# A change to a kernel

A Trainium2 kernel in raw Bass. Each change is traced through the code before it is run; then its result is given, and at the end why.

## The inputs

From the reference program:

~~~python
kernel_name = 'mk_gnn_ffn_d1_gnn_r8_68f33d'
~~~

The reference program's inputs, by name, type and shape:

~~~text
x: float32 [6250, 256]
src: int32 [106250]
dst: int32 [106250]
edge_weight: float32 [106250]
L0_gnn_W: float32 [256, 256]
L0_gnn_a1: float32 [256, 1]
L0_gnn_a2: float32 [256, 1]
L0_ffn_W_fx: float32 [256, 512]
L0_ffn_b_fx: float32 [512]
L0_ffn_W_x: float32 [256, 512]
L0_ffn_b_x: float32 [512]
L0_ffn_W_slice: float32 [64, 64]
L0_ffn_b_slice: float32 [64]
L0_ffn_W_q: float32 [64, 64]
L0_ffn_W_k: float32 [64, 64]
L0_ffn_W_v: float32 [64, 64]
L0_ffn_W_out: float32 [512, 256]
L0_ffn_b_out: float32 [256]
L0_ffn_temperature: float32 [1, 8, 1, 1]
~~~

## The kernel

This version passes the check below. Parts that the changes do not touch are left out, as marked.

~~~python
import numpy as np
from contextlib import ExitStack
import concourse.bass as bass
from concourse import mybir
F32 = mybir.dt.float32
BF16 = mybir.dt.bfloat16
I32 = mybir.dt.int32
U8 = mybir.dt.uint8
ALU = mybir.AluOpType
ACT = mybir.ActivationFunctionType
AX = mybir.AxisListType
P = 128
N = 6250
F = 256
E = 106250
NB = -(-N // P)
TAIL = N - (NB - 1) * P
ECOL = E // P
EREST = E - ECOL * P
EC = 832
TQ = 19
T = NB * TQ
OV = -(-(E // P + NB) // 2) * 2
PB = TQ * P + P
LL = NB * PB + OV * P + (EC - ECOL) * P
GC = 32
HC = GC // 2
NG = EC // GC
GS = GC + 1
VB = 2 * NB
G0 = 2
assert NG % 2 == 0 and (NG - G0) * 2 == NB - 1
UG = (5, 10, 15, TQ)
BF = 5
AH = 9
H = 8
G = 64
D = 64
HG = H * G
NP2 = H // 2
GW = F + 1
U = 8
Q = 7
assert NB % Q == 0
EPS = 1e-5
SCALE = float(D) ** -0.5
ds = bass.ds
class Chain:
    def __init__(self, eng, sem):
        self.eng, self.sem, self.n, self.loop, self.per = eng, sem, 0, 0, 0
    def __call__(self, ins):
        ins.then_inc(self.sem, 1)
        self.n += 1
        self.eng.wait_ge(self.sem, self.loop + self.n)
        return self
    def enter(self, i, first, per):
        self.loop = (i - first) * per
    def leave(self, count, per):
        self.loop = 0
        self.n += (count - 1) * per
def build(nc, x, src, dst, ew, W, a1, a2, W_fx, b_fx, W_x, b_x, W_slice, b_slice, W_q, W_k, W_v,
          W_out, b_out, temp, out, gtab, srt, ovs):
    with ExitStack() as ctx:
        def sb(name, shape, dt=F32):
            return ctx.enter_context(nc.sbuf_tensor(name, shape, dt))
        def sem(name):
            return ctx.enter_context(nc.semaphore(name))
        bank = [ctx.enter_context(nc.psum_tensor(f"bank{i}", [P, 512], F32)) for i in range(8)]
        res = sb("res", [P, NB, F])
        big = sb("big", [P, 4 * NB * P])
        swt = big[:, :].rearrange("p (c n) -> p c n", c=4)
        accf = big[:, 0:NB * GW]
        srec = sb("srec", [P, 2, T])
        rows_t = sb("rows", [P, TQ * GW])
        rows = rows_t[:, :].rearrange("p (u w) -> p u w", w=GW)
        S_t = sb("S", [P, TQ * P])
        S = S_t[:, :].rearrange("p (u r) -> p u r", r=P)
        class Carve:
            def __init__(self, t, at, end):
                self.t, self.at, self.end = t, at, end
            def __call__(self, n, dt=F32):
                v = self.t[:, self.at:self.at + n]
                self.at += n
                assert self.at <= self.end
                return v if dt == F32 else v.bitcast(dt)
        carve = Carve(big, NB * GW, 4 * NB * P)
        rowi = carve(EC, I32)
        coli = carve(EC, I32)
# ... lines 89 to 97 left out
        zeros = carve(LL // P)
        cnt, ntf, ctf, base = carve(NB), carve(NB), carve(NB), carve(NB)
        nti = carve(NB, I32)
        first = carve(NB)
        limit = carve(NB)
        jump = carve(NB)
        st6 = carve(6 * NB).rearrange("p (b s) -> p b s", s=6)
        mean = carve(NB)
        var, lnv, rstd, nmr, nwt = carve(NB), carve(NB), carve(NB), carve(NB), carve(NB)
        carve = Carve(rows_t, 0, TQ * GW)
        mask = carve(EC // 4, U8)
        onesb = carve(EC // 2, BF16)
        lower = carve(P)
        lowerb = carve(P // 2, BF16)
        iotab = carve(P // 2, BF16)
        iota1 = carve(P)
        carve = Carve(big, 0, NB * GW)
        hot_s = [carve(HC * P).rearrange("p (j s) -> p j s", s=P) for k in range(2)]
        hot_v = [carve(HC * VB).rearrange("p (j v b) -> p j v b", v=2, b=NB) for k in range(2)]
        GSB = -(-NB * GS // 2)
        flags = [carve(GSB, BF16)[:, 0:NB * GS] for k in range(2)]
        flags3 = [t.rearrange("p (b j) -> p b j", j=GS) for t in flags]
        reset = carve(GSB, BF16)[:, 0:NB * GS]
        run = carve(GSB, BF16)[:, 0:NB * GS]
        run3 = run.rearrange("p (b j) -> p b j", j=GS)
        buckets = carve(NB * GC // 2, BF16).rearrange("p (b j) -> p b j", j=GC)
        prod = carve(NB * GC // 2, BF16).rearrange("p (b j) -> p b j", j=GC)
        cntp = [carve(NB, BF16) for k in range(2)]
        runs = [carve(P)[0:VB, :] for k in range(2)]
        firstc = carve(1)
        over = carve(1)
        oneb = carve(1, BF16)[:, 0:1]
        carve = Carve(rows_t, 0, TQ * GW)
        offi = carve(OV, I32)
        iota_t = carve(OV)
        ge = carve(OV)
        orec = carve(2)
        oreci = carve(1, I32)
        oidx = carve(1, I32)
        olo = carve(2, I32)
        olof = carve(1)
        orow = carve(GW)
        oS = carve(P)
        carve = Carve(S_t, 0, TQ * P)
        Wg = carve(2 * GW).rearrange("p (k w) -> p k w", k=2)
        Gt = carve(2 * GW).rearrange("p (k w) -> p k w", k=2)
        a2b = carve(F)
        xn1 = carve(2 * F).rearrange("p (k f) -> p k f", k=2)
        xT1 = carve(2 * F).rearrange("p (k f) -> p k f", k=2)
        carve = Carve(rows_t, 0, TQ * GW)
        Wfx = carve(2 * HG).rearrange("p (k n) -> p k n", k=2)
        Wo = carve(NP2 * F).rearrange("p (c f) -> p c f", f=F)
        Pm = carve(NP2 * F).rearrange("p (c f) -> p c f", f=F)
        bfx = carve(HG)[0:1, :]
        nbT = carve(HG)[0:1, :]
        bob = carve(F)[0:G, :]
        W3 = carve(3 * P).rearrange("p (i n) -> p i n", n=P)
        carve = Carve(S_t, 0, TQ * P)
        stg = carve(2 * HG).rearrange("p (k n) -> p k n", k=2)
        ot = carve(2 * F).rearrange("p (k f) -> p k f", k=2)
        iota = sb("iota", [P, P])
        iotap = sb("iotap", [P, 1])
        ident = sb("ident", [P, P])
        ones = sb("ones", [P, P])
        valid = sb("valid", [P, NB])
        padf = sb("padf", [P, 1])
        a1b = sb("a1b", [P, F])
        Wxs = sb("Wxs", [P, 2, HG])
        bxs = sb("bxs", [1, HG])
        zrow = sb("zrow", [1, P])
        Ws2 = sb("Ws2", [P, P])
        tb = sb("tb", [P, H])
        bsr = sb("bsr", [1, G])
        bxc = sb("bxc", [P, NP2])
        Wxr = srec[:, :, :].rearrange("p t k -> p (t k)")[:, 0:1024].rearrange("p (k m f) -> p k m f", k=2, m=2)
        WxT = rows_t[:, 2048:2048 + 1024].rearrange("p (c f) -> p c f", f=F)
        novi = sb("novi", [1, 1], I32)
        slowi = sb("slowi", [1, 1], I32)
        idx = sb("idx", [VB, 2], I32)
        ctcol = sb("ctcol", [NB, 1])
        part = sb("part", [P, Q])
        sm = sb("sm", [P, 2, 4])
        hm = sb("hm", [P, 3, H])
        RI, ZD, ZA, EX, LG, LD, VA, LV, RS, NW, NM = range(11)
# ... lines 182 to 184 left out
        def col(n):
            return bc[:, n:n + 1]
        ring_s = sb("ring_s", [P, 2, U], I32)
        ring_r = sb("ring_r", [P, 2, U])
# ... lines 189 to 191 left out
        lof = sb("lof", [P, 2, TQ])
        ovr = sb("ovr", [P, 2, GW])
        ag = sb("ag", [P, GW])
        xn = sb("xn", [P, F])
        xT = sb("xT", [P, F])
# ... lines 197 to 200 left out
        def pairs(t, n=P):
            return t.rearrange("p (c n) -> p c n", n=n)
        MnT = S_t[:, 0:2 * HG].rearrange("p (k n) -> p k n", k=2)
        Mn = S_t[:, 2 * HG:4 * HG].rearrange("p (c f) -> p c f", f=F)
        tokc = pairs(S_t[:, 4 * HG:4 * HG + F], G)
        srf = srec[:, :, :].rearrange("p k t -> p (k t)")
        tokd = pairs(srf[:, 0:HG])
# ... lines 208 to 229 left out
        s_stage = sem("s_stage")
        s_scat = [sem(f"s_scat{k}") for k in range(2)]
        s_pack = sem("s_pack")
        s_flag = sem("s_flag")
        s_base = sem("s_base")
        s_bs = sem("s_bs")
        s_cp = sem("s_cp")
        s_tot = sem("s_tot")
        s_idx0 = sem("s_idx0")
        s_hs = sem("s_hs")
        s_hv = sem("s_hv")
        s_put = sem("s_put")
        s_out = sem("s_out")
        s_run = sem("s_run")
        s_long = sem("s_long")
        s_longt = sem("s_longt")
        s_slow = sem("s_slow")
        s_gen = sem("s_gen")
        s_srec0 = sem("s_srec0")
# ... lines 249 to 276 left out
        s_gx = sem("s_gx")
        s_gt = sem("s_gt")
        s_gd = [sem(f"s_gd{k}") for k in range(2)]
# ... lines 280 to 299 left out
        s_M = sem("s_M")
# ... lines 301 to 322 left out
        LAST = NB - 1
        block = ctx.enter_context(nc.Block())
        @block.sync
        def _(sp):
# ... lines 327 to 336 left out
            for d, s in wloads:
                sp.dma_start(d, s).then_inc(s_w, 16)
            sp.dma_start(res[:, 0:LAST, :], x[0:LAST * P, :].rearrange("(b p) f -> p b f", p=P)).then_inc(s_x, 16)
            sp.dma_start(res[0:TAIL, LAST, :], x[LAST * P:N, :]).then_inc(s_x, 16)
            def store_g(b, k):
                sp.wait_ge(s_gt, b + 1)
                sp.dma_start(gtab[ds(b * P, P), :], Gt[:, k, :]).then_inc(s_gd[k], 16)
            with sp.Fori(0, NB // 2) as i:
                for k in range(2):
# ... lines 346 to 348 left out
            slow = sp.to_reg(sp.value_load(slowi[0:1, 0:1], min_val=0, max_val=1))
            sp.wait_ge(s_run, 16 * NG)
            with sp.If_ne(slow, 0):
                for k in range(2):
# ... lines 353 to 355 left out
            def lists(lo, hi, sem):
                for k in range(2):
                    sp.dma_start(srec[:, k, lo * TQ:hi * TQ].rearrange("p (b t) -> p b t", t=TQ),
                                 srt[k * LL + lo * PB:k * LL + hi * PB, :].rearrange("(b q) o -> b (q o)", q=PB)[:, 0:TQ * P]
                                 .rearrange("b (p t) -> p b t", t=TQ)).then_inc(sem, 16)
# ... lines 361 to 373 left out
            def load_ov(b, k, start=False):
                if not start:
                    sp.wait_ge(s_ev, b - 1)
                sp.dma_start(ovr[:, k, :], ovs[:, ds(b, 1), :].rearrange("p o w -> p (o w)")).then_inc(s_ov[k], 16)
# ... lines 378 to 391 left out
            def store_o(b, k, n=P):
                sp.wait_ge(s_os, b + 1)
                sp.dma_start(out[ds(b * P, n), :], ot[0:n, k, :]).then_inc(s_od[k], 16)
# ... lines 395 to 401 left out
        def _(pool):
# ... lines 403 to 413 left out
            def values(g, k):
                pool.wait_ge(s_flag, g + 1)
                for h in range(2):
                    if not (isinstance(g, int) and g == 0):
                        pool.wait_ge(s_put, g * 2 + h - 1)
                    for i, t in enumerate((packf, ewf)):
                        m = pool.tensor_tensor(hot_v[h][:, :, i, :],
                                               flags3[k][:, :, 1 + h * HC:1 + (h + 1) * HC].rearrange("p b j -> p j b"),
                                               t[:, ds(g * GC + h * HC, HC)].unsqueeze(2).broadcast_to([P, HC, NB]), ALU.mult)
                    m.then_inc(s_hv, 1)
            def send(g, k):
                if isinstance(g, int) and g == 0:
                    pool.wait_ge(s_zdma, 32)
                else:
                    pool.wait_ge(s_run, g * 16)
                pool.wait_ge(s_idx0, g + 1)
                pool.wait_ge(s_out, g + 1)
                pool.sem_inc(s_tick, 1)
                pool.indirect_dma_start(
                    srt[:, :], bass.IndirectOffsetOnAxis(ap=idx[:, k:k + 1], axis=0), runs[k], None).then_inc(s_run, 16)
# ... lines 434 to 460 left out
            with pool.If_ne(slow, 0):
# ... lines 462 to 465 left out
                with pool.Fori(1, EC // (2 * U)) as i:
                    for k in range(2):
                        scatter(i, k)
            pool.wait_ge(s_gd[0], 16 * (NB // 2 + 1))
            pool.wait_ge(s_gd[1], 16 * (NB // 2))
            with pool.If_ne(slow, 0):
                pool.wait_ge(s_nov, 1)
# ... lines 473 to 482 left out
            def gather(b, k, start=False):
                pool.wait_ge(s_idx, b + 1)
                for lo, hi in zip((0,) + UG, UG):
                    if not start:
                        pool.wait_ge(s_seg, b * TQ - TQ + hi)
                        pool.sem_inc(s_tick, 1)
                    for u in range(lo, hi):
                        pool.indirect_dma_start(
                            rows[:, u, :], None, gtab[:, :],
                            bass.IndirectOffsetOnAxis(ap=ring_i[:, k, u:u + 1], axis=0)).then_inc(s_row[u], 16)
            gather(0, 0, True)
            gather(1, 1)
            with pool.Fori(1, NB // 2) as i:
                for k in range(2):
                    gather(i * 2 + k, k)
            gather(LAST, 0)
        @block.vector
        def _(dve):
            step = Chain(dve, s_dve)
            v = nc.vector
            v.memset(rowi[:, ECOL:EC], NB * P)
            v.memset(coli[:, ECOL:EC], 0)
            v.memset(ewf[:, ECOL:EC], 0.0).then_inc(s_clear, 1)
            v.memset(zeros, 0.0).then_inc(s_clear, 1)
            v.memset(res[:, LAST, :], 0.0).then_inc(s_clear, 1)
            v.memset(Ws2[:, :], 0.0).then_inc(s_zero, 1)
            v.memset(zrow[:, :], 0.0).then_inc(s_zs, 1)
            v.memset(reset, 1.0)
            step(v.memset(oneb, 1.0))
            v.memset(reset.rearrange("p (b j) -> p b j", j=GS)[:, :, 0:1], 0.0)
            dve.wait_ge(s_const, 7)
            v.tensor_scalar(ident[:, :], iota[:, :], iotap[:, 0:1], None, ALU.is_equal)
            v.tensor_scalar(lower, iota[:, :], iotap[:, 0:1], None, ALU.is_gt)
            v.tensor_scalar(lowerb, iota[:, :], iotap[:, 0:1], None, ALU.is_gt)
            step(v.tensor_copy(iotab, iota[:, :]))
# ... lines 518 to 523 left out
            step(v.tensor_scalar(padf[:, :], iotap[:, :], float(TAIL), None, ALU.is_ge))
            step(v.tensor_scalar(valid[:, LAST:NB], padf[:, :], -1.0, 1.0, ALU.mult, ALU.add))
            dve.wait_ge(s_edge, 96)
            step(v.tensor_scalar(sloti, rowi, 7, None, ALU.logical_shift_right))
            step(v.tensor_scalar(tmpi, rowi, P - 1, None, ALU.bitwise_and))
            step(v.tensor_copy(hif, sloti))
            step(v.tensor_copy(hib, sloti))
            step(v.scalar_tensor_tensor(tmpi, coli, 7, tmpi, ALU.logical_shift_left, ALU.bitwise_or))
            v.tensor_copy(packf, tmpi).then_inc(s_pack, 1)
            def flag(g, k):
                if not (isinstance(g, int) and g < 2):
                    dve.wait_ge(s_hv, g * 2 - 2)
                v.tensor_tensor(flags3[k][:, :, 1:GS],
                                hib[:, ds(g * GC, GC)].unsqueeze(1).broadcast_to([P, NB, GC]),
                                buckets, ALU.is_equal).then_inc(s_flag, 1)
            def rank(g, k):
                start = isinstance(g, int) and g == 0
                dve.wait_ge(s_bs, g + 1)
                step(v.tensor_tensor_scan(run, reset, flags[k], 0.0, ALU.mult, ALU.add))
                if not (isinstance(g, int) and g < 2):
                    dve.wait_ge(s_tot, g - 1)
                v.tensor_tensor(cntp[k][:, :].rearrange("p (v b) -> p v b", v=2),
                                run3[:, :, GC:GS].rearrange("p b o -> p o b").broadcast_to([P, 2, NB]),
                                flags3[k][:, :, 0:1].rearrange("p b o -> p o b").broadcast_to([P, 2, NB]),
                                ALU.subtract).then_inc(s_cp, 1)
                step(v.tensor_tensor(prod, run3[:, :, 1:GS], flags3[k][:, :, 1:GS], ALU.mult))
                step(v.tensor_reduce(rankf[:, ds(g * GC, GC)], prod.rearrange("p b j -> p j b"), AX.X, ALU.add))
                for h in range(2):
                    if not start:
                        dve.wait_ge(s_put, g * 2 + h - 1)
                    v.tensor_tensor(hot_s[h],
                                    rankf[:, ds(g * GC + h * HC, HC)].unsqueeze(2).broadcast_to([P, HC, P]),
                                    iota1.unsqueeze(1).broadcast_to([P, HC, P]), ALU.is_equal).then_inc(s_hs, 1)
            def place(g, k, last=False):
                dve.wait_ge(s_tot, g + 1)
                if last:
                    return
                if not (isinstance(g, int) and g == 0):
                    dve.wait_ge(s_run, g * 16)
                v.tensor_scalar(idx[:, 1 - k:2 - k], bank[2][0:VB, 0:1], float(TQ * P), firstc[0:VB, :],
                                ALU.min, ALU.add).then_inc(s_idx0, 1)
            flag(0, 0)
            flag(1, 1)
            rank(0, 0)
            place(0, 0)
            flag(2, 0)
            rank(1, 1)
            place(1, 1)
            dve.wait_ge(s_w, 16 * len(wloads))
            for k in range(2):
                step(v.tensor_tensor_reduce(xn1[:, k, :], Wg[:, k, 0:F], a2b, 1.0, 0.0, ALU.mult, ALU.add,
                                            accum_out=Wg[:, k, F:GW]))
            step(v.tensor_scalar(tb[:, :], tb[:, :], 0.1, 5.0, ALU.max, ALU.min))
            step(v.reciprocal(tb[:, :], tb[:, :]))
            dve.wait_ge(s_wxs, 1)
            tbc = tb[:, :].unsqueeze(2)
            for k in range(2):
# ... lines 581 to 589 left out
            def stats(b, view):
                return v.bn_stats(st6[:, ds(b, 1), :].rearrange("p o s -> p (o s)"), view)
            def norm_stats():
                v.tensor_tensor(mean[:, :], st6[:, :, 1], st6[:, :, 4], ALU.add)
# ... lines 594 to 607 left out
                for q in range(Q):
                    stats(i * Q + q, res[:, ds(i * Q + q, 1), :].rearrange("p o f -> p (o f)"))
            step(v.tensor_copy(part[:, 0:1], iota[:, 0:1]))
            norm_stats()
            def gate(b, k, first):
                dve.wait_ge(s_gx, b + 1)
                step(v.tensor_scalar(sm[:, k, 1:2], sm[:, k, 0:1], 1.0, None, ALU.add))
                if not first:
                    dve.wait_ge(s_gd[k], (b - k) * 8)
                step(v.reciprocal(Gt[:, k, F:GW], sm[:, k, 1:2]))
                v.tensor_scalar(Gt[:, k, 0:F], bank[3 + k][:, 0:F], Gt[:, k, F:GW], None,
                                ALU.mult).then_inc(s_gt, 1)
            def both(g, k, i, last=False):
                if not last:
                    flag(g + 1, 1 - k)
                rank(g, k)
                place(g, k, last)
                if i is not None:
                    for j in range(2):
                        gate(i * 2 - 2 + j, j, isinstance(i, int) and i == 1)
            both(G0, 0, None)
            both(G0 + 1, 1, 1)
            n0 = step.n
            with dve.Fori(1, (NG - G0) // 2 - 1) as i:
                step.enter(i, 1, 2 * (2 * 2 + 3))
                for k in range(2):
                    both(i * 2 + (G0 + k), k, i * 2 + k)
            assert step.n - n0 == 2 * (2 * 2 + 3)
            step.leave((NG - G0) // 2 - 2, 2 * (2 * 2 + 3))
            both(NG - 2, 0, NG - 2 - G0)
            both(NG - 1, 1, NG - 1 - G0, True)
            step(v.tensor_reduce(part[:, 0:1], rankf, AX.X, ALU.max))
            step(v.tensor_scalar(part[:, 1:2], part[:, 0:1], float(P), None, ALU.is_gt))
            step(v.tensor_scalar(part[0:VB, 2:3], bank[2][0:VB, 0:1], float(TQ * P), None, ALU.is_gt))
            v.tensor_tensor(part[0:VB, 1:2], part[0:VB, 1:2], part[0:VB, 2:3], ALU.max).then_inc(s_long, 1)
            dve.wait_ge(s_longt, 1)
            step(v.tensor_reduce(part[0:1, 3:4], bank[0][0:1, 0:P], AX.X, ALU.max))
            v.tensor_copy(slowi[:, :], part[0:1, 3:4]).then_inc(s_slow, 1)
            dve.wait_ge(s_slow, 1)
            slow = dve.to_reg(dve.value_load(slowi[0:1, 0:1], min_val=0, max_val=1))
            for j in range(2):
                gate(NB - 3 + j, j, False)
            gate(LAST, 0, False)
            with dve.If_ne(slow, 0):
                gstep = Chain(dve, s_gen)
                dve.wait_ge(s_run, 16 * NG)
                v.memset(accf, 0.0)
                gstep(v.memset(slotf[:, 0:ECOL], 0.0))
                with dve.Fori(0, NB // Q) as i:
                    gstep.enter(i, 0, Q + 1)
                    for q in range(Q):
                        gstep(v.tensor_scalar(scan, hif, iota[:, ds(i * Q + q, 1)], 0.0, ALU.is_equal, ALU.add,
                                              accum_out=part[:, q:q + 1]))
                    gstep(v.tensor_copy(cnt[:, ds(i * Q, Q)], part[:, :]))
                gstep.leave(NB // Q, Q + 1)
                dve.sem_inc(s_cnt, 1)
                gstep(v.tensor_scalar(first[:, :], iota[:, 0:NB], float(PB), None, ALU.mult))
                gstep(v.tensor_scalar(limit[:, :], first[:, :], float(TQ * P), None, ALU.add))
                dve.wait_ge(s_pre, 1)
                gstep(v.tensor_scalar(ntf[:, :], bank[0][:, 64:64 + NB], float(-TQ * P), 0.0, ALU.add, ALU.max))
                gstep(v.tensor_scalar(nti[:, :], ntf[:, :], float(P - 1), None, ALU.add))
                gstep(v.tensor_scalar(nti[:, :], nti[:, :], 7, None, ALU.logical_shift_right))
# ... lines 670 to 675 left out
                gstep(v.tensor_scalar(base[:, :], base[:, :], -1.0, None, ALU.add))
                v.tensor_scalar(novi[:, :], ctf[0:1, NB - 1:NB], 1.0, None, ALU.max).then_inc(s_nov, 1)
                dve.wait_ge(s_nov, 1)
                with dve.Fori(0, NB) as b:
                    gstep.enter(b, 0, 6)
                    gstep(v.tensor_scalar(mask[:, :], hif, iota[:, ds(b, 1)], None, ALU.is_equal))
                    gstep(v.tensor_tensor_scan(scan, onesb[:, :], mask[:, :], base[:, ds(b, 1)], ALU.mult, ALU.add))
# ... lines 683 to 689 left out
            with dve.If_ne(slow, 0):
# ... lines 691 to 708 left out
                with dve.Fori(0, nov) as t:
# ... lines 710 to 719 left out
                    dve.wait_ge(s_oseg, t + 1)
                    v.tensor_tensor(accf[:, ds(off, GW)], accf[:, ds(off, GW)], bank[0][:, 0:GW], ALU.add).then_inc(s_oadd, 1)
                    dve.wait_ge(s_oadd, t + 2)
            step(v.tensor_copy(part[:, :], iota[:, 0:Q]))
            v.tensor_copy(var[:, 0:Q], part[:, :]).then_inc(s_ovd, 1)
            dve.wait_ge(s_srec0, 32)
            def decode(b, k):
                r = pki[:, :]
                step(v.tensor_copy(r, srec[:, 0, ds(b * TQ, TQ)]))
                step(v.tensor_scalar(loi[:, :], r, P - 1, None, ALU.bitwise_and))
                v.tensor_copy(lof[:, k, :], loi[:, :])
                v.tensor_scalar(ring_i[:, k, :], r, 7, None, ALU.logical_shift_right).then_inc(s_idx, 1)
                dve.wait_ge(s_idx, b + 1)
            def select(b, k, lo, hi, start=False):
                for u in range(lo, hi):
                    if not start:
                        dve.wait_ge(s_seg, b * TQ - TQ + u + 1)
                    v.tensor_scalar(S[:, u, :], iota[:, :], lof[:, k, u:u + 1], srec[:, 1, ds(b * TQ + u, 1)],
                                    ALU.is_equal, ALU.mult).then_inc(s_S, 1)
            def feat(b):
                return res[:, ds(b, 1), :].rearrange("p o f -> p (o f)")
            def take(b, k, last):
                dve.wait_ge(s_seg, b * TQ + TQ)
                dve.wait_ge(s_ov[k], (b - k) * 8 + 16)
                v.tensor_tensor(ag[:, :], bank[k][:, 0:GW], ovr[:, k, :], ALU.add).then_inc(s_ev, 1)
                dve.wait_ge(s_ev, b + 1)
                if last:
                    step(v.tensor_tensor(ag[:, F:GW], ag[:, F:GW], padf[:, :], ALU.add))
            def gnn(b):
# ... lines 749 to 753 left out
                dve.wait_ge(s_l1, b * 2 + 2)
                v.scalar_tensor_tensor(col(LD), col(ZD), 0.0, col(LG), ALU.max, ALU.add).then_inc(s_l2, 1)
                dve.wait_ge(s_rel, b + 1)
                step(v.tensor_tensor(pos[:, :], pos[:, :], feat(b), ALU.add))
# ... lines 758 to 770 left out
            def heads(t):
                return t.rearrange("p (h g) -> p h g", g=G)
            def softmax(b, start=False):
                dve.wait_ge(s_lm, b + 1)
                step(v.tensor_reduce(hm[:, 0, :], heads(bank[4][:, :]), AX.X, ALU.max))
                v.tensor_tensor(heads(lg[:, :]), heads(bank[4][:, :]),
                                hm[:, 0, :].unsqueeze(2).broadcast_to([P, H, G]), ALU.subtract).then_inc(s_ls, 1)
                dve.wait_ge(s_le, b + 1)
                step(v.tensor_reduce(hm[:, 1, :], heads(lg[:, :]), AX.X, ALU.add))
                step(v.reciprocal(hm[:, 2, :], hm[:, 1, :]))
                if not start:
                    dve.wait_ge(s_M, b)
                v.tensor_tensor(heads(sw[:, :]), heads(lg[:, :]),
                                hm[:, 2, :].unsqueeze(2).broadcast_to([P, H, G]), ALU.mult).then_inc(s_sw, 1)
            def main(b, k, left, start=False):
                if left >= 1:
                    select(b + 1, 1 - k, AH, TQ)
                take(b, k, left == 0)
                if left >= 2:
                    decode(b + 2, k)
                gnn(b)
                if left >= 2:
                    select(b + 2, k, 0, AH)
                if left == 0:
                    v.memset(W3[:, :, :], 0.0).then_inc(s_w3z, 1)
                softmax(b, start)
# ... lines 797 to 799 left out
            select(1, 1, 0, AH)
            n0 = step.n
            main(0, 0, 2, True)
            main(1, 1, 2)
            per = step.n - n0
            dve.wait_ge(s_srec1, 32)
            with dve.Fori(1, NB // 2 - 1) as i:
                step.enter(i, 1, per)
                for k in range(2):
                    main(i * 2 + k, k, 2)
            step.leave(NB // 2 - 2, per)
            main(NB - 3, 0, 2)
            main(NB - 2, 1, 1)
            main(NB - 1, 0, 0)
            dve.wait_ge(s_M, NB)
            for t in (tokd, qd, vd, ad):
                v.memset(t[:, :, :], 0.0)
            step(v.tensor_scalar(nrm[:, 0, :], bank[5][:, 0:NP2], 1e-5, None, ALU.add))
            step(v.reciprocal(nrm[:, 1, :], nrm[:, 0, :]))
            step(v.tensor_tensor(nrm[:, 2, :], bank[5][:, 0:NP2], nrm[:, 1, :], ALU.mult))
            for c in range(NP2):
                m = v.tensor_scalar(Mn[:, c, :], bank[2 + c // 2][:, (c % 2) * F:(c % 2 + 1) * F], nrm[:, 1, c:c + 1], None,
                                    ALU.mult)
            m.then_inc(s_mic, 1)
            mid = [0]
            def waitmid():
                mid[0] += 1
                dve.wait_ge(s_mid, mid[0])
# ... lines 828 to 830 left out
            v.tensor_copy(nbT, bank[6][0:1, :]).then_inc(s_mic, 1)
            def halves(dst, psum, last=None):
                w = psum.rearrange("p (c n) -> p c n", n=P)
                v.tensor_copy(dst[0:G, :, 0:G], w[0:G, :, 0:G])
                return v.tensor_copy(dst[G:P, :, G:P], w[G:P, :, G:P])
            waitmid()
            halves(tokd, bank[7][:, :])
# ... lines 838 to 845 left out
            sc = bank[7][:, 0:NP2 * G].rearrange("p (c n) -> p c n", n=G)
            step(v.tensor_reduce(nrm[:, 0, :], sc, AX.X, ALU.max))
            v.tensor_tensor(al[:, :, :], sc, nrm[:, 0, :].unsqueeze(2).broadcast_to([P, NP2, G]),
                            ALU.subtract).then_inc(s_mic, 1)
            dve.wait_ge(s_mia, 1)
            step(v.tensor_reduce(nrm[:, 1, :], al[:, :, :], AX.X, ALU.add))
            step(v.reciprocal(nrm[:, 2, :], nrm[:, 1, :]))
            for lo in (0, G):
                m = v.tensor_tensor(ad[lo:lo + G, :, lo:lo + G], al[lo:lo + G, :, :],
# ... lines 855 to 865 left out
            def result(b, k, first):
                dve.wait_ge(s_o, b + 1)
                if not first:
                    dve.wait_ge(s_od[k], (b - k) * 8)
                v.tensor_tensor(ot[:, k, :], bank[4 + k][:, 0:F], feat(b), ALU.add).then_inc(s_os, 1)
# ... lines 871 to 877 left out
        def _(act):
# ... lines 879 to 884 left out
            def guess(n, d, t, v):
                act.wait_ge(s_var, n)
                step(a.activation(t, v, ACT.Ln))
                a.activation(d, t, ACT.Exp, scale=-0.5).then_inc(s_rs0, 1)
            def front(g, k):
                act.wait_ge(s_base, g + 1)
                if not (isinstance(g, int) and g < 2):
                    act.wait_ge(s_cp, g - 1)
                a.copy(flags3[k][:, :, 0:1].rearrange("p b o -> p (b o)"), bank[0][:, 0:NB]).then_inc(s_bs, 1)
            def runs_out(g, k):
                act.wait_ge(s_put, g * 2 + 2)
                if not (isinstance(g, int) and g < 2):
                    act.wait_ge(s_run, g * 16 - 16)
                a.copy(runs[k], bank[1 + 4 * k][0:VB, 0:P]).then_inc(s_out, 1)
            def xnorm(b, k, first):
                if not first:
                    act.wait_ge(s_xt, b - 1)
                a.activation(xn1[:, k, :], res[:, ds(b, 1), :].rearrange("p o f -> p (o f)"), ACT.Identity,
                             bias=nmr[:, ds(b, 1)], scale=rstd[:, ds(b, 1)]).then_inc(s_xn, 1)
            def xtrans(b, k, first):
                act.wait_ge(s_xt, b + 1)
                if not first:
                    act.wait_ge(s_gm, b - 1)
                a.copy(xT1[:, k, :], bank[6 + k][:, 0:F]).then_inc(s_xc, 1)
            def gate(b, k, first):
                act.wait_ge(s_gm, b + 1)
                if not first:
                    act.wait_ge(s_gt, b - 1)
                a.activation(sm[:, k, 0:1], bank[3 + k][:, F:GW], ACT.Exp, scale=-1.0).then_inc(s_gx, 1)
            def both(g, k, i, last=False):
                first = isinstance(i, int) and i == 0
                if not first:
                    for j in range(2):
                        gate(i * 2 - 2 + j, j, isinstance(i, int) and i == 1)
                for j in range(2):
                    xnorm(i * 2 + j, j, first)
                if not last:
                    front(g + 1, 1 - k)
                runs_out(g - 1, 1 - k)
                for j in range(2):
                    xtrans(i * 2 + j, j, first)
            front(0, 0)
            front(1, 1)
            runs_out(0, 0)
            front(2, 0)
            guess(1, rstd[:, :], lnv[:, :], nwt[:, :])
            act.wait_ge(s_rs, 1)
            both(G0, 0, 0)
            both(G0 + 1, 1, 1)
            with act.Fori(1, (NG - G0) // 2 - 1) as i:
                for k in range(2):
                    both(i * 2 + (G0 + k), k, i * 2 + k)
            both(NG - 2, 0, NG - 2 - G0)
            both(NG - 1, 1, NG - 1 - G0, True)
            for j in range(2):
                gate(NB - 3 + j, j, False)
            runs_out(NG - 1, 1)
            xnorm(LAST, 0, False)
            xtrans(LAST, 0, False)
            gate(LAST, 0, False)
            def main(b, start=False):
                act.wait_ge(s_z1, b + 1)
                a.activation(col(EX), col(ZA), ACT.Exp).then_inc(s_l1, 1)
                act.wait_ge(s_l1, b * 2 + 1)
                a.activation(col(LG), col(EX), ACT.Ln, bias=1.0).then_inc(s_l1, 1)
                if not start:
                    act.wait_ge(s_x1, b)
                a.activation(pos[:, :], ag[:, 0:F], ACT.Relu, scale=col(RI)).then_inc(s_rel, 1)
                act.wait_ge(s_l2, b + 1)
                a.activation(neg[:, :], neg[:, :], ACT.Exp, scale=col(LD)).then_inc(s_ex, 1)
                step.n = 1
                step.loop = b
                guess(b + 2, col(RS), col(LV), col(VA))
                act.wait_ge(s_rs, b + 2)
                if not start:
                    act.wait_ge(s_M, b)
                a.activation(xn[:, :], res[:, ds(b, 1), :].rearrange("p o f -> p (o f)"), ACT.Identity,
                             bias=col(NM), scale=col(RS)).then_inc(s_xn, 1)
                if not start:
                    keep(b - 1)
                act.wait_ge(s_xt, b + NB + 1)
                if not start:
                    act.wait_ge(s_lm, b)
                a.copy(xT[:, :], bank[6][:, 0:F]).then_inc(s_xc, 1)
                act.wait_ge(s_ls, b + 1)
                a.activation(lg[:, :], lg[:, :], ACT.Exp).then_inc(s_le, 1)
            def keep(b):
                act.wait_ge(s_wt, b + 1)
                a.copy(swt[:, :, ds(b * P, P)], bank[7][:, :].rearrange("p (c n) -> p c n", n=P)).then_inc(s_wc, 1)
# ... lines 974 to 976 left out
            with act.Fori(1, NB) as b:
                main(b)
            keep(LAST)
            act.wait_ge(s_mic, 5)
            a.activation(al[:, :, :], al[:, :, :], ACT.Exp, scale=SCALE).then_inc(s_mia, 1)
            act.wait_ge(s_mic, 9)
            def load(b, k, first):
                if not first:
                    act.wait_ge(s_o, b - 1)
                a.copy(stg[:, k, :].rearrange("p (c n) -> p c n", n=P), swt[:, :, ds(b * P, P)]).then_inc(s_wl, 1)
# ... lines 987 to 993 left out
        def _(pe):
            def mm(o, l, r, start=True, stop=True):
                return nc.tensor.matmul(o, l, r, start=start, stop=stop, skip_group_check=True)
# ... lines 997 to 1008 left out
            def above(g, k):
                pe.wait_ge(s_flag, g + 1)
                if not (isinstance(g, int) and g == 0):
                    pe.wait_ge(s_bs, g)
                for j in range(GC):
                    m = mm(bank[0][:, 0:NB], lowerb, flags3[k][:, :, 1 + j], j == 0, j == GC - 1)
                m.then_inc(s_base, 1)
            def put(g, k, h):
                pe.wait_ge(s_hv, g * 2 + h + 1)
                pe.wait_ge(s_hs, g * 2 + h + 1)
                if h == 0 and not (isinstance(g, int) and g < 2):
                    pe.wait_ge(s_out, g - 1)
                for j in range(HC):
                    m = mm(bank[1 + 4 * k][0:VB, 0:P], hot_v[h][:, j, :, :].rearrange("p v b -> p (v b)"), hot_s[h][:, j, :],
                           h == 0 and j == 0, h == 1 and j == HC - 1)
                m.then_inc(s_put, 1)
            def total(g, k):
                pe.wait_ge(s_cp, g + 1)
                if not (isinstance(g, int) and g == 0):
                    pe.wait_ge(s_idx0, g + 1)
                mm(bank[2][0:VB, 0:1], cntp[k], oneb, isinstance(g, int) and g == 0, False).then_inc(s_tot, 1)
            def transposes(n, src, ps):
                pe.wait_ge(s_xn, n + 1)
                for c in range(2):
                    t = nc.tensor.transpose(ps[:, c * P:(c + 1) * P], src[:, c * P:(c + 1) * P], ident[:, :])
                t.then_inc(s_xt, 1)
            def xtrans(b, k, first):
                if not first:
                    pe.wait_ge(s_xc, b - 1)
                transposes(b, xn1[:, k, :], bank[6 + k])
            def support(b, k, first):
                pe.wait_ge(s_xc, b + 1)
                if not first:
                    pe.wait_ge(s_gt, b - 1)
                mm(bank[3 + k][:, 0:GW], xT1[:, k, 0:P], Wg[:, 0, :], True, False)
                mm(bank[3 + k][:, 0:GW], xT1[:, k, P:F], Wg[:, 1, :], False, True).then_inc(s_gm, 1)
            def both(g, k, i, last=False):
                first = isinstance(i, int) and i == 0
                if not last:
                    above(g + 1, 1 - k)
                for j in range(2):
                    xtrans(i * 2 + j, j, first)
                total(g, k)
                put(g, k, 0)
                for j in range(2):
                    support(i * 2 + j, j, first)
                put(g, k, 1)
            above(0, 0)
            above(1, 1)
            total(0, 0)
            put(0, 0, 0)
            put(0, 0, 1)
            above(2, 0)
            total(1, 1)
            pe.wait_ge(s_wxd, 1)
            put(1, 1, 0)
            put(1, 1, 1)
            both(G0, 0, 0)
            both(G0 + 1, 1, 1)
            with pe.Fori(1, (NG - G0) // 2 - 1) as i:
                for k in range(2):
                    both(i * 2 + (G0 + k), k, i * 2 + k)
            both(NG - 2, 0, NG - 2 - G0)
            both(NG - 1, 1, NG - 1 - G0, True)
            pe.wait_ge(s_long, 1)
            nc.tensor.transpose(bank[0][0:1, 0:P], part[:, 1:2], ident[:, :]).then_inc(s_longt, 1)
            xtrans(LAST, 0, False)
            support(LAST, 0, False)
            pe.wait_ge(s_slow, 1)
            slow = pe.to_reg(pe.value_load(slowi[0:1, 0:1], min_val=0, max_val=1))
            with pe.If_ne(slow, 0):
# ... lines 1080 to 1088 left out
                    m = mm(bank[1 + c][0:1, 0:w], ones[0:NB, 0:1], ge[0:NB, c * w:(c + 1) * w])
                m.then_inc(s_gs, 1)
                pe.wait_ge(s_off, 1)
                with pe.Fori(0, nov) as t:
                    pe.wait_ge(s_orow, t * 16 + 16)
                    pe.wait_ge(s_oS, t * 4 + 4)
                    pe.wait_ge(s_oadd, t + 1)
                    mm(bank[0][:, 0:GW], oS, orow).then_inc(s_oseg, 1)
            pe.wait_ge(s_zs, 1)
            pe.wait_ge(s_wxd, 1)
            pe.wait_ge(s_ovd, 1)
            for c in (2, 3, 5):
                m = mm(bank[c][:, :], zrow[0:1, 0:P], bxs[:, :], True, False)
            m.then_inc(s_mz, 1)
            def segment(b, k, lo, hi, start=False):
                for u in range(lo, hi):
                    pe.wait_ge(s_row[u], b * 16 + 16)
                    pe.wait_ge(s_S, b * TQ + u + 1)
                    if u == 0 and not start:
                        pe.wait_ge(s_ev, b - 1)
                    mm(bank[k][:, 0:GW], S[:, u, :], rows[:, u, :], u == 0, u == TQ - 1).then_inc(s_seg, 1)
            def logits(b, start=False):
                if not start:
                    pe.wait_ge(s_ls, b)
                pe.wait_ge(s_xc, b + NB + 1)
                mm(bank[4][:, :], ones[0:1, :], bxs[:, :], True, False)
                mm(bank[4][:, :], xT[:, 0:P], Wxs[:, 0, :], False, False)
                mm(bank[4][:, :], xT[:, P:F], Wxs[:, 1, :], False, True).then_inc(s_lm, 1)
            def sums(b, start=False):
                pe.wait_ge(s_sw, b + 1)
                if not start:
                    pe.wait_ge(s_wc, b)
                for c in range(NP2):
                    t = nc.tensor.transpose(bank[7][:, c * P:(c + 1) * P], sw[:, c * P:(c + 1) * P], ident[:, :])
                t.then_inc(s_wt, 1)
                for c in range(NP2):
                    w = sw[:, c * P:(c + 1) * P]
                    mm(bank[2 + c // 2][:, (c % 2) * F:(c % 2 + 1) * F], w, xn[:, :], False, False)
                    m = mm(bank[5][:, c:c + 1], w, valid[:, ds(b, 1)], False, False)
                m.then_inc(s_M, 1)
            def main(b, k, left, start=False, second=False):
                if left:
                    segment(b + 1, 1 - k, 0, 4, start)
                if not start:
                    sums(b - 1, second)
                if left:
                    segment(b + 1, 1 - k, 4, 10)
                transposes(b + NB, xn[:, :], bank[6][:, 0:F])
                if left:
                    segment(b + 1, 1 - k, 10, 12)
                logits(b, start)
                if left:
                    segment(b + 1, 1 - k, 12, TQ)
# ... lines 1142 to 1150 left out
            def waitmic(n=1):
                mic[0] += n
                pe.wait_ge(s_mic, mic[0])
# ... lines 1154 to 1192 left out
            def product(b, k, first):
                pe.wait_ge(s_wl, b + 1)
                if not first:
                    pe.wait_ge(s_os, b - 1)
                for c in range(NP2):
                    m = mm(bank[4 + k][:, 0:F], stg[:, k, c * P:(c + 1) * P], Pm[:, c, :], c == 0, c == NP2 - 1)
                m.then_inc(s_o, 1)
# ... lines 1200 to 1205 left out
_INS = ['x', 'src', 'dst', 'edge_weight', 'L0_gnn_W', 'L0_gnn_a1', 'L0_gnn_a2', 'L0_ffn_W_fx', 'L0_ffn_b_fx',
        'L0_ffn_W_x', 'L0_ffn_b_x', 'L0_ffn_W_slice', 'L0_ffn_b_slice', 'L0_ffn_W_q', 'L0_ffn_W_k', 'L0_ffn_W_v',
        'L0_ffn_W_out', 'L0_ffn_b_out', 'L0_ffn_temperature']
def kernel(**inputs):
# ... lines 1210 to 1215 left out
    for name in _INS:
        a = _np.ascontiguousarray(inputs[name])
        arrays[f"in_{name}_dram"] = a
        args.append(nc.dram_tensor(f"in_{name}_dram", a.shape, _mybir.dt.from_np(a.dtype), kind="ExternalInput").ap())
    out = nc.dram_tensor("out_0_dram", (N, F), F32, kind="ExternalOutput").ap()
    gtab = nc.dram_tensor("gated_rows_dram", (NB * P, GW), F32, kind="Internal").ap()
    srt = nc.dram_tensor("sorted_edges_dram", (2 * LL, 1), F32, kind="Internal").ap()
    ovs = nc.dram_tensor("overflow_sums_dram", (P, NB, GW), F32, kind="Internal").ap()
# ... lines 1224 to 1227 left out
~~~

## The check

Each version is built for the chip and then run in the instruction-level simulator with its race detector on. The run must end, and the outputs must be finite and agree with the reference within bounds. A version can fail by a data race, a semaphore race, a deadlock, NaN or inf, wrong values, a read of memory that it has not written, or a refusal by the build. The simulator fills memory that was never written with NaN and refuses most reads of bytes that still belong to an earlier tile. The race detector takes semaphore waits and drains, with what follows from them, as order. Queue order serves between TensorE's matmuls and transposes, except in the row-tile case below; on another engine it does not order a compute instruction's write after an earlier compute instruction's read, whatever the distance. It also counts as data races, when nothing orders them, two engines on one PSUM bank and 32-partition quadrant, reads included; two matmuls from different row tiles of one tiling mode into one bank and quadrant; and two Pool instructions in which different Q7 cores both read or both write the same 16 partitions, the cores being counted from each operand's start partition. A wait on an engine's compute instruction covers its earlier compute instructions. Most reads of SBUF or PSUM bytes last written under another tensor's name are refused, padding included.

## Change 1, to the kernel above

~~~diff
--- before.py
+++ after.py
@@ -18,7 +18,7 @@
 ECOL = E // P
 EREST = E - ECOL * P
 EC = 832
-TQ = 19
+TQ = 18
 T = NB * TQ
 OV = -(-(E // P + NB) // 2) * 2
 PB = TQ * P + P
@@ -71,10 +71,12 @@
         swt = big[:, :].rearrange("p (c n) -> p c n", c=4)
         accf = big[:, 0:NB * GW]
         srec = sb("srec", [P, 2, T])
-        rows_t = sb("rows", [P, TQ * GW])
-        rows = rows_t[:, :].rearrange("p (u w) -> p u w", w=GW)
-        S_t = sb("S", [P, TQ * P])
-        S = S_t[:, :].rearrange("p (u r) -> p u r", r=P)
+        RW = max(TQ * GW, 4736)
+        SW = max(TQ * P, 2308)
+        rows_t = sb("rows", [P, RW])
+        rows = rows_t[:, 0:TQ * GW].rearrange("p (u w) -> p u w", w=GW)
+        S_t = sb("S", [P, SW])
+        S = S_t[:, 0:TQ * P].rearrange("p (u r) -> p u r", r=P)
         class Carve:
             def __init__(self, t, at, end):
                 self.t, self.at, self.end = t, at, end
@@ -104,7 +106,7 @@
         st6 = carve(6 * NB).rearrange("p (b s) -> p b s", s=6)
         mean = carve(NB)
         var, lnv, rstd, nmr, nwt = carve(NB), carve(NB), carve(NB), carve(NB), carve(NB)
-        carve = Carve(rows_t, 0, TQ * GW)
+        carve = Carve(rows_t, 0, RW)
         mask = carve(EC // 4, U8)
         onesb = carve(EC // 2, BF16)
         lower = carve(P)
@@ -127,7 +129,7 @@
         firstc = carve(1)
         over = carve(1)
         oneb = carve(1, BF16)[:, 0:1]
-        carve = Carve(rows_t, 0, TQ * GW)
+        carve = Carve(rows_t, 0, RW)
         offi = carve(OV, I32)
         iota_t = carve(OV)
         ge = carve(OV)
@@ -138,13 +140,13 @@
         olof = carve(1)
         orow = carve(GW)
         oS = carve(P)
-        carve = Carve(S_t, 0, TQ * P)
+        carve = Carve(S_t, 0, SW)
         Wg = carve(2 * GW).rearrange("p (k w) -> p k w", k=2)
         Gt = carve(2 * GW).rearrange("p (k w) -> p k w", k=2)
         a2b = carve(F)
         xn1 = carve(2 * F).rearrange("p (k f) -> p k f", k=2)
         xT1 = carve(2 * F).rearrange("p (k f) -> p k f", k=2)
-        carve = Carve(rows_t, 0, TQ * GW)
+        carve = Carve(rows_t, 0, RW)
         Wfx = carve(2 * HG).rearrange("p (k n) -> p k n", k=2)
         Wo = carve(NP2 * F).rearrange("p (c f) -> p c f", f=F)
         Pm = carve(NP2 * F).rearrange("p (c f) -> p c f", f=F)
@@ -152,7 +154,7 @@
         nbT = carve(HG)[0:1, :]
         bob = carve(F)[0:G, :]
         W3 = carve(3 * P).rearrange("p (i n) -> p i n", n=P)
-        carve = Carve(S_t, 0, TQ * P)
+        carve = Carve(S_t, 0, SW)
         stg = carve(2 * HG).rearrange("p (k n) -> p k n", k=2)
         ot = carve(2 * F).rearrange("p (k f) -> p k f", k=2)
         iota = sb("iota", [P, P])
@@ -161,6 +163,7 @@
         ones = sb("ones", [P, P])
         valid = sb("valid", [P, NB])
         padf = sb("padf", [P, 1])
+        zcol = sb("zcol", [P, 1])
         a1b = sb("a1b", [P, F])
         Wxs = sb("Wxs", [P, 2, HG])
         bxs = sb("bxs", [1, HG])
@@ -236,6 +239,8 @@
         s_cp = sem("s_cp")
         s_tot = sem("s_tot")
         s_idx0 = sem("s_idx0")
+        s_prod = sem("s_prod")
+        s_gr = sem("s_gr")
         s_hs = sem("s_hs")
         s_hv = sem("s_hv")
         s_put = sem("s_put")
@@ -505,6 +510,7 @@
             v.memset(ewf[:, ECOL:EC], 0.0).then_inc(s_clear, 1)
             v.memset(zeros, 0.0).then_inc(s_clear, 1)
             v.memset(res[:, LAST, :], 0.0).then_inc(s_clear, 1)
+            v.memset(zcol[:, :], 0.0)
             v.memset(Ws2[:, :], 0.0).then_inc(s_zero, 1)
             v.memset(zrow[:, :], 0.0).then_inc(s_zs, 1)
             v.memset(reset, 1.0)
@@ -536,7 +542,7 @@
                 v.tensor_tensor(flags3[k][:, :, 1:GS],
                                 hib[:, ds(g * GC, GC)].unsqueeze(1).broadcast_to([P, NB, GC]),
                                 buckets, ALU.is_equal).then_inc(s_flag, 1)
-            def rank(g, k):
+            def rank(g, k, i=None):
                 start = isinstance(g, int) and g == 0
                 dve.wait_ge(s_bs, g + 1)
                 step(v.tensor_tensor_scan(run, reset, flags[k], 0.0, ALU.mult, ALU.add))
@@ -546,7 +552,10 @@
                                 run3[:, :, GC:GS].rearrange("p b o -> p o b").broadcast_to([P, 2, NB]),
                                 flags3[k][:, :, 0:1].rearrange("p b o -> p o b").broadcast_to([P, 2, NB]),
                                 ALU.subtract).then_inc(s_cp, 1)
-                step(v.tensor_tensor(prod, run3[:, :, 1:GS], flags3[k][:, :, 1:GS], ALU.mult))
+                v.tensor_tensor(prod, run3[:, :, 1:GS], flags3[k][:, :, 1:GS], ALU.mult).then_inc(s_prod, 1)
+                if i is not None:
+                    gates(i - 1, isinstance(i, int) and i == 1)
+                dve.wait_ge(s_prod, g + 1)
                 step(v.tensor_reduce(rankf[:, ds(g * GC, GC)], prod.rearrange("p b j -> p j b"), AX.X, ALU.add))
                 for h in range(2):
                     if not start:
@@ -554,10 +563,8 @@
                     v.tensor_tensor(hot_s[h],
                                     rankf[:, ds(g * GC + h * HC, HC)].unsqueeze(2).broadcast_to([P, HC, P]),
                                     iota1.unsqueeze(1).broadcast_to([P, HC, P]), ALU.is_equal).then_inc(s_hs, 1)
-            def place(g, k, last=False):
+            def place(g, k):
                 dve.wait_ge(s_tot, g + 1)
-                if last:
-                    return
                 if not (isinstance(g, int) and g == 0):
                     dve.wait_ge(s_run, g * 16)
                 v.tensor_scalar(idx[:, 1 - k:2 - k], bank[2][0:VB, 0:1], float(TQ * P), firstc[0:VB, :],
@@ -565,10 +572,9 @@
             flag(0, 0)
             flag(1, 1)
             rank(0, 0)
+            flag(2, 0)
             place(0, 0)
-            flag(2, 0)
             rank(1, 1)
-            place(1, 1)
             dve.wait_ge(s_w, 16 * len(wloads))
             for k in range(2):
                 step(v.tensor_tensor_reduce(xn1[:, k, :], Wg[:, k, 0:F], a2b, 1.0, 0.0, ALU.mult, ALU.add,
@@ -614,28 +620,31 @@
                 step(v.tensor_scalar(sm[:, k, 1:2], sm[:, k, 0:1], 1.0, None, ALU.add))
                 if not first:
                     dve.wait_ge(s_gd[k], (b - k) * 8)
-                step(v.reciprocal(Gt[:, k, F:GW], sm[:, k, 1:2]))
-                v.tensor_scalar(Gt[:, k, 0:F], bank[3 + k][:, 0:F], Gt[:, k, F:GW], None,
-                                ALU.mult).then_inc(s_gt, 1)
+                v.reciprocal(Gt[:, k, F:GW], sm[:, k, 1:2]).then_inc(s_gr, 1)
+            def gates(i, first):
+                dve.wait_ge(s_gx, i * 2 + 2)
+                step(v.tensor_scalar(sm[:, :, 1:2], sm[:, :, 0:1], 1.0, None, ALU.add))
+                if not first:
+                    for k in range(2):
+                        dve.wait_ge(s_gd[k], i * 16)
+                v.reciprocal(Gt[:, :, F:GW], sm[:, :, 1:2]).then_inc(s_gr, 2)
             def both(g, k, i, last=False):
                 if not last:
                     flag(g + 1, 1 - k)
-                rank(g, k)
-                place(g, k, last)
-                if i is not None:
-                    for j in range(2):
-                        gate(i * 2 - 2 + j, j, isinstance(i, int) and i == 1)
+                place(g - 1, 1 - k)
+                rank(g, k, i)
             both(G0, 0, None)
             both(G0 + 1, 1, 1)
             n0 = step.n
             with dve.Fori(1, (NG - G0) // 2 - 1) as i:
-                step.enter(i, 1, 2 * (2 * 2 + 3))
+                step.enter(i, 1, 2 * 3)
                 for k in range(2):
                     both(i * 2 + (G0 + k), k, i * 2 + k)
-            assert step.n - n0 == 2 * (2 * 2 + 3)
-            step.leave((NG - G0) // 2 - 2, 2 * (2 * 2 + 3))
+            assert step.n - n0 == 2 * 3
+            step.leave((NG - G0) // 2 - 2, 2 * 3)
             both(NG - 2, 0, NG - 2 - G0)
             both(NG - 1, 1, NG - 1 - G0, True)
+            dve.wait_ge(s_tot, NG)
             step(v.tensor_reduce(part[:, 0:1], rankf, AX.X, ALU.max))
             step(v.tensor_scalar(part[:, 1:2], part[:, 0:1], float(P), None, ALU.is_gt))
             step(v.tensor_scalar(part[0:VB, 2:3], bank[2][0:VB, 0:1], float(TQ * P), None, ALU.is_gt))
@@ -645,8 +654,7 @@
             v.tensor_copy(slowi[:, :], part[0:1, 3:4]).then_inc(s_slow, 1)
             dve.wait_ge(s_slow, 1)
             slow = dve.to_reg(dve.value_load(slowi[0:1, 0:1], min_val=0, max_val=1))
-            for j in range(2):
-                gate(NB - 3 + j, j, False)
+            gates(NB // 2 - 1, False)
             gate(LAST, 0, False)
             with dve.If_ne(slow, 0):
                 gstep = Chain(dve, s_gen)
@@ -811,9 +819,9 @@
             main(NB - 3, 0, 2)
             main(NB - 2, 1, 1)
             main(NB - 1, 0, 0)
-            dve.wait_ge(s_M, NB)
             for t in (tokd, qd, vd, ad):
                 v.memset(t[:, :, :], 0.0)
+            dve.wait_ge(s_M, NB)
             step(v.tensor_scalar(nrm[:, 0, :], bank[5][:, 0:NP2], 1e-5, None, ALU.add))
             step(v.reciprocal(nrm[:, 1, :], nrm[:, 0, :]))
             step(v.tensor_tensor(nrm[:, 2, :], bank[5][:, 0:NP2], nrm[:, 1, :], ALU.mult))
@@ -909,8 +917,12 @@
             def gate(b, k, first):
                 act.wait_ge(s_gm, b + 1)
                 if not first:
-                    act.wait_ge(s_gt, b - 1)
+                    act.wait_ge(s_gr, b - 1)
                 a.activation(sm[:, k, 0:1], bank[3 + k][:, F:GW], ACT.Exp, scale=-1.0).then_inc(s_gx, 1)
+            def gated(b, k):
+                act.wait_ge(s_gr, b + 1)
+                a.activation(Gt[:, k, 0:F], bank[3 + k][:, 0:F], ACT.Identity, bias=zcol[:, 0:1],
+                             scale=Gt[:, k, F:GW]).then_inc(s_gt, 1)
             def both(g, k, i, last=False):
                 first = isinstance(i, int) and i == 0
                 if not first:
@@ -922,6 +934,9 @@
                     front(g + 1, 1 - k)
                 runs_out(g - 1, 1 - k)
                 for j in range(2):
+                    if not first:
+                        gated(i * 2 - 2 + j, j)
+                for j in range(2):
                     xtrans(i * 2 + j, j, first)
             front(0, 0)
             front(1, 1)
@@ -940,8 +955,11 @@
                 gate(NB - 3 + j, j, False)
             runs_out(NG - 1, 1)
             xnorm(LAST, 0, False)
+            for j in range(2):
+                gated(NB - 3 + j, j)
             xtrans(LAST, 0, False)
             gate(LAST, 0, False)
+            gated(LAST, 0)
             def main(b, start=False):
                 act.wait_ge(s_z1, b + 1)
                 a.activation(col(EX), col(ZA), ACT.Exp).then_inc(s_l1, 1)
@@ -1050,9 +1068,9 @@
                     xtrans(i * 2 + j, j, first)
                 total(g, k)
                 put(g, k, 0)
+                put(g, k, 1)
                 for j in range(2):
                     support(i * 2 + j, j, first)
-                put(g, k, 1)
             above(0, 0)
             above(1, 1)
             total(0, 0)
~~~

### Trace

1. The hunks in order.
- TQ becomes 18, which feeds T, PB, LL and UG.
- `rows_t` and `S_t` get the sizes RW = 4736 and SW = 2308. Their carves end there.
- New names: `zcol`, `s_prod`, `s_gr`, and the `zcol` memset on VectorE.
- `rank` replaces the step on `prod` by `s_prod` and runs `gates` before the reduce.
- `place` loses `last`. `place(g - 1, 1 - k)` now runs in `both(g)`, and `flag(2, 0)` precedes `place(0, 0)`.
- `gate` ends at the reciprocal. `gates` handles both slots and adds 2 to `s_gr`. Chain counts become 2 * 3, and `dve.wait_ge(s_tot, NG)` is added.
- Four memsets move ahead of the `s_M` wait.
- ScalarE `gate` waits on `s_gr`. New `gated` reads `bank[3 + k]`, writes `Gt` and raises `s_gt`.
- TensorE issues both puts before the supports.

2. Sizes. The largest rows carve is 1024 * 3 + 512 * 2 + 256 + 384 = 4736, which fits exactly. The first S carve is 514 + 514 + 256 + 512 + 512 = 2308, also exact. `tokc` ends at 2304 and `WxT` at 3072. `srec` has 2 * 49 * 18 = 1764 words per partition, and `Wxr` needs 1024. UG is (5, 10, 15, 18), so every slot 0..17 is gathered, and `segment(..., 12, TQ)` stops at 17. Sizes hold for the printed views. Views in lines 208 to 229 are not visible.

3. Is the Chain count right? Each loop `both` steps the scan, the `gates` add and the reduce, so 3 per call and 6 per trip. The loop runs i = 1..10, with g = 4..23 and gates(1)..gates(20). Before it comes gates(0), after it gates(21), gates(22), gates(23). These cover blocks 0..47, and `gate(LAST, 0, False)` covers 48. The count agrees.

4. Can `prod`, `run` or `flags` be overwritten early? The wait `s_prod >= g + 1` precedes the reduce and covers earlier VectorE reads of `run` and `flags`. The reduce is itself a step, so the next `prod` write follows it. `flag(g+1)` waits `s_hv >= 2g`, which is values(g-1). PE's reads in above(g-1) lie behind the `s_bs` wait in rank(g-1). Ordered.

5. Does the delayed `place` lock the queues? total(g) needs `s_idx0 >= g+1`, given by place(g-1), which both(g) issues before rank(g). place(g-1) needs `s_tot >= g` from total(g-1) and `s_run >= 16(g-1)` from send(g-2). It writes the idx column of parity g, last read by send(g-2). For g = 2: place(1) needs `s_tot` 2 and `s_run` 16. For g = 25: place(24) needs 25 and 384. The flag ahead of it needs values(g-1). A Pool send ahead of those values can only be send(g-2) or older, since send(g-1) needs put(g-1), and those need only place(g-3). No cycle. The final bank 2 read has `s_tot >= 26`.

6. Does `gates` lock with ScalarE? In both(3,1,1), ScalarE issues gate(0) and gate(1), giving `s_gx` = 2. VectorE gates(0) then sets `s_gr` to 2, and gated(0) and gated(1) need 1 and 2. xtrans(2) follows, and support(2) waits `s_gt >= 1`. At the end gated(46) and gated(47) need `s_gr` 47 and 48, met by gates(23) at 48. gate(LAST) then gives 49 for gated(48). Puts need `s_hs` after `gates`, whose `s_gx` comes from supports of the previous `both`. It moves.

7. Slot reuse. gate(2i) on ScalarE waits `s_gr >= 2i-1`, so the `sm` inputs have been read. The next VectorE `sm[..., 1:2]` write waits on an `s_gx` that follows that same `s_gr`. `Gt` is rewritten after `s_gd[k] >= 16i`, i earlier stores per slot. `Gt[:, k, F:GW]` reaches gated through `s_gr`, and the store through `s_gt`. `zcol` is an fp32 [P, 1] bias, written before any reciprocal, so `s_gr` covers it. The increment of 2: the Trainium skill's overview gives compute semaphore increments as 1 against 16 for DMA. No printed builder line refuses 2, which leaves a small uncertainty.

8. Who last reads banks 3 and 4, and what guards their next writer? Inside the loop support(b) waits `s_gt >= b-1`, after gated(b-2). That is sound. The last block is 48, with k = 0 and bank 3: `gated(LAST, 0)` on ScalarE reads `bank[3][:, 0:F]` and adds 1 to `s_gt`, reaching 49. Before the change this read was on VectorE.

9. The next writer of bank 3 is TensorE: `for c in (2, 3, 5): m = mm(bank[c][:, :], zrow..., bxs..., True, False)`. Its waits are `s_zs >= 1`, `s_wxd >= 1` and `s_ovd >= 1`; earlier on its queue is `s_slow >= 1`. Does one imply gated(48)? `s_zs` is an early memset, and `s_wxd` was already waited on before put(1). `s_slow` precedes gates(23). `s_ovd` is raised on VectorE after gate(LAST), which waits `s_gx >= 49`. That covers ScalarE up to gate(48), but gated(48) follows it and itself waits for the reciprocal. After the reciprocal, with `slow` = 0, VectorE runs only two small copies before `s_ovd`. Neither waits on `s_gt` or any later ScalarE result.

10. Does the slow branch close it? With `slow` = 1, TensorE waits on `s_orow`. Pool raises it presumably after `s_gd[0] >= 400`, which implies `s_gt` 49, so that branch probably orders the pair. It needs a block above 18 * 128 = 2304 edges against an average near 2168, or a rank above 128. Random edges usually stay below both. With `slow` = 0 nothing orders ScalarE's read of bank 3 against the TensorE write. The Trainium skill's PSUM page says a TensorE write beside a ScalarE read on one bank and quadrant raises `PSUM_COLLISION` and mostly corrupts the read. Here even the same columns are touched.

11. The rest. The early memsets of `tokd`, `qd`, `vd` and `ad` no longer wait for sums(48). `tokd` lies in `srec`, whose last selects precede the `s_seg` wait in `take`. The other three are placed in unseen lines and remain open. Put before support on TensorE uses banks 1 and 5 against 3 and 4, harmless.

12. Weighing. Space, counts, loop handshakes and slot reuse close. The hand-over of bank 3 after block 48 lost its cover when the reader moved from VectorE to ScalarE, while TensorE still waits only on `s_ovd`. The forecast is a data race, certain for the detector whenever the slow branch is not taken. Smaller doubts are the increment of 2 and the unseen placement of `qd`, `vd` and `ad`.

Verdict before the run: it fails with a data race (chance of passing: 8 in 100).

### Result

The version failed with a data race.

~~~text
PsumBankConflict: PSUM bank conflict (core 0): PE WRITE(bank3) and the earlier Activation READ(bank3) both use PSUM bank 3, partitions 0-31, and nothing orders them: the earlier instruction is Activation instruction #252 and engine PE is only synchronized with Activation instructions through #251.
Prior Instruction I-3272 : ACT Activation wait:S[s_gr]>=49 out=[dt.float32@S_set+514:[[2308, 128], [1, 256]]] in=[dt.float32@bank3_set:[[512, 128], [1, 256]], dt.float32@zcol_set:[[1, 128], [1, 1]], dt.float32@S_set+770:[[2308, 128], [1, 1]], 0] func=ActivationFunctionType.Identity  update:S[s_gt]++1
Current Instruction I-4203 :  PE Matmult out=[dt.float32@bank3_set:[[512, 128], [1, 512]]] in=[dt.float32@bxs_set:[[512, 1], [1, 512]], dt.float32@zrow_set:[[128, 1], [1, 128]]] start_tensor_calc=True stop_tensor_calc=False tile_size=(32, 128) tile_position=(0, 0) 
~~~

## Trying a fix

Steps 8 to 10 found this fault. The prior instruction, Activation #252 with `s_gr` >= 49 and output at S+514, is `gated(LAST, 0)`. The current one is the `zrow` by `bxs` matmul into bank3. PE is synchronized only through #251, `gate(LAST, 0, False)`, so it needs the `s_gt` count of block 48.

~~~diff
--- before.py
+++ after.py
@@ -1116,4 +1116,5 @@
             pe.wait_ge(s_wxd, 1)
             pe.wait_ge(s_ovd, 1)
+            pe.wait_ge(s_gt, NB)
             for c in (2, 3, 5):
                 m = mm(bank[c][:, :], zrow[0:1, 0:P], bxs[:, :], True, False)
~~~

`s_gt` rises once per `gated` call, 49 times, so the wait at NB covers ScalarE's last reads of banks 3 and 4 before the `zrow` matmuls and the later `logits`. No cycle arises: `support(LAST, 0, False)` is already issued, and the reciprocal needs nothing behind this wait. The main remaining risk is a fault hidden so far: the early memsets of `qd`, `vd` and `ad`, whose placement is not printed, may meet the last reads of `sums(48)`. Chance of passing: 82 in 100.

The patched version passed the check.

The run confirms the missing order on bank 3, and that the early memsets of `qd`, `vd` and `ad`, which the forecast left open, pass the check; the patched version was not run on a chip. The patch cures the fault and keeps the whole change. TensorE's `zrow` matmuls may no longer overlap `gated(LAST, 0)`. The same wait on VectorE, ahead of the copy that raises `s_ovd`, would also serve.

## Why change 1 failed

Two engines on one PSUM bank and quadrant need an order, reads included: the check's race rule and the Trainium skill's PSUM page both say so. In the passing kernel VectorE itself did the last read of bank 3, ahead of `s_ovd` on its own queue, so TensorE's wait on `s_ovd` covered it. On a chip the read could return wrong data if the two overlap, as nothing prevents it; not run there.

The trace in hindsight. The forecast was right. Step 9 decided it, by finding that `s_ovd` covers ScalarE "up to gate(48)" and no further. Steps 8 and 12 hold with it: step 8 names the read, and step 12 the outcome when the slow branch is not taken.

Step 10's "presumably" and step 11's "remain open" rested on left-out lines. With the patched version, the increment of 2 on `s_gr` (step 7), the views of step 2 and the early memsets of `qd`, `vd` and `ad` are settled for the check, since the patch leaves all of them in place.

To carry over. When the last read of a PSUM bank moves to another engine, look past the loop for the bank's next writer, and check that one of its waits covers the moved read itself and not just the instruction before it.
